# A change to a kernel

A Trainium2 kernel in Tile for eight cores. Each change is traced through the code before it is run; then its result is given, and at the end why.

## The inputs

From the reference program:

~~~python
kernel_name = 'mk_flamingo_gated_d1_seqx_r8_f7473f'
~~~

The reference program's inputs, by name, type and shape, before any split over the cores:

~~~text
x: bfloat16 [8, 256, 128]
ctx_512: bfloat16 [8, 64, 64]
g_xattn: bfloat16 [1]
g_ffn: bfloat16 [1]
L0_xattn_Wk: bfloat16 [128, 128]
L0_xattn_bk: bfloat16 [128]
L0_xattn_Wq: bfloat16 [128, 128]
L0_xattn_bq: bfloat16 [128]
L0_xattn_Wv: bfloat16 [128, 128]
L0_xattn_bv: bfloat16 [128]
L0_xattn_Wck: bfloat16 [64, 128]
L0_xattn_bck: bfloat16 [128]
L0_xattn_Wcq: bfloat16 [128, 128]
L0_xattn_bcq: bfloat16 [128]
L0_xattn_Wcv: bfloat16 [64, 128]
L0_xattn_bcv: bfloat16 [128]
L0_xattn_Wp: bfloat16 [128, 128]
L0_xattn_bp: bfloat16 [128]
L0_ffn_Wr: bfloat16 [128, 8]
L0_ffn_br: bfloat16 [8]
L0_ffn_ln_g: bfloat16 [128]
L0_ffn_ln_b: bfloat16 [128]
L0_ffn_W1: bfloat16 [8, 128, 512]
L0_ffn_b1: bfloat16 [8, 512]
L0_ffn_W2: bfloat16 [8, 512, 128]
L0_ffn_b2: bfloat16 [8, 128]
~~~

## The kernel

This version passes the check below.

~~~python
import numpy as np
from concourse import mybir
F32, F16, B16 = mybir.dt.float32, mybir.dt.float16, mybir.dt.bfloat16
AF, OP = mybir.ActivationFunctionType, mybir.AluOpType
EPS = 1e-5
EPS2 = EPS * EPS / (1.0 + EPS)
CLN = float((1.0 + EPS) ** -0.5)
SHIFT = 3.5
SCALE = float(1.0 / np.sqrt(8.0))
DVE_EXPERTS = (0, 2, 4, 6)
def input_shard_spec():
    s = ("core_a", "core_b", "hbm")
    return {"x": (s, None, None), "ctx_512": (s, None, None)}
def kernel(tc, ins, outs):
    from contextlib import ExitStack
    nc = tc.nc
    V, S, G, T = nc.vector, nc.scalar, nc.gpsimd, nc.tensor
    out = outs[0]
    var = (np.arange(128) // 8) % 4
    cf = np.zeros((128, 32), np.float32)
    for j in range(4):
        cf[:, j] = var == j
    cf[:, 4] = (var == 0) | (var == 1)
    cf[:, 5] = (var == 2) | (var == 3)
    cf[:, 6] = (var == 0) | (var == 2)
    cf[:, 7] = (var == 1) | (var == 3)
    cf[:, 8:16] = np.arange(8)[None]
    cf[:, 16] = -SHIFT
    cf[:, 17] = -0.5
    cf[:, 18] = 0.5
    c16 = np.eye(128, dtype=np.float16)
    cf_d = nc.inline_tensor(cf, name="cf")
    id32_d = nc.inline_tensor(np.eye(128, dtype=np.float32), name="id32")
    c16_d = nc.inline_tensor(c16, name="c16")
    W = {k: ins["L0_xattn_" + k] for k in ("Wk", "Wq", "Wv", "Wck", "Wcq", "Wcv", "Wp")}
    bia = {k: ins["L0_xattn_" + k] for k in ("bk", "bq", "bv", "bck", "bcq", "bcv", "bp")}
    Fn = {k: ins["L0_ffn_" + k] for k in ("Wr", "br", "ln_g", "ln_b", "W1", "b1", "W2", "b2")}
    with ExitStack() as es:
        cp = es.enter_context(tc.sbuf_pool(name="const", bufs=1))
        wk = es.enter_context(tc.sbuf_pool(name="work", bufs=2))
        pp = es.enter_context(tc.sbuf_pool(name="probs", bufs=16))
        hp = es.enter_context(tc.sbuf_pool(name="hid", bufs=4))
        ps = es.enter_context(tc.psum_pool(name="ps", bufs=4))
        pa = es.enter_context(tc.psum_pool(name="pa", bufs=1))
        pe = es.enter_context(tc.psum_pool(name="pe", bufs=2))
        def load(eng, shape, dtype, src, name):
            t = cp.tile(shape, dtype, name=name)
            eng.dma_start(out=t[:], in_=src)
            return t
        SY = nc.sync
        def powr(o, i, eps, col):
            ve = wk.tile([128, 1], F32, name="ve")
            V.tensor_scalar(ve[:], i, eps, None, OP.add)
            G.tensor_tensor(o, ve[:], cst[:, col : col + 1], OP.pow)
        rows = cp.tile([6, 128], B16, name="rows")
        rb = cp.tile([1, 384], B16, name="rb")
        def row(eng, i, n):
            eng.dma_start(out=rows[i : i + 1, :], in_=n[:].unsqueeze(0))
        ms = tc.manual_schedule()
        ms.__enter__()
        x_sb = load(SY, [128, 2, 128], B16, ins["x"][0].rearrange("(t p) c -> p t c", p=128), "x_sb")
        k16 = load(S, [128, 128], F16, c16_d[:, :], "k16")
        row(G, 0, bia["bq"])
        wkk = load(SY, [128, 128], B16, W["Wk"][:, :], "wk")
        cst = load(S, [128, 32], F32, cf_d[:, :], "cst")
        row(G, 1, bia["bk"])
        wq = load(SY, [128, 128], B16, W["Wq"][:, :], "wq")
        row(G, 2, bia["bcq"])
        zf = cp.tile([1, 288], F16, name="zf")
        V.memset(zf[:], 0.0)
        warm = cp.tile([1, 2], F32, name="warm")
        S.activation(warm[:, 0:1], zf[0:1, 0:1], AF.Exp)
        ctx = load(S, [64, 64], B16, ins["ctx_512"][0], "ctx")
        wcq = load(SY, [128, 128], B16, W["Wcq"][:, :], "wcq")
        wck = load(S, [64, 128], B16, W["Wck"][:, :], "wck")
        row(G, 3, bia["bck"])
        wv = load(SY, [128, 128], B16, W["Wv"][:, :], "wv")
        wcv = load(S, [64, 128], B16, W["Wcv"][:, :], "wcv")
        gg = cp.tile([128, 2], B16, name="gg")
        id16 = k16[:]
        ones = cp.tile([1, 128], F16, name="ones")
        V.memset(ones[:], 1.0)
        va = cp.tile([128, 2, 16, 9], F16, name="va")
        V.memset(va[:], 1.0)
        vcx = cp.tile([128, 4, 2, 2, 9], F16, name="vcx")
        V.memset(vcx[:], 0.0)
        V.memset(vcx[0:64, :, :, 0, 8:9], 1.0)
        V.memset(vcx[64:128, :, :, 1, 8:9], 1.0)
        zrow = zf[:]
        st = cp.tile([128, 2, 6], F32, name="st")
        mv = [cp.tile([128, 2], F32, name=f"mv{t}") for t in range(2)]
        rs = [cp.tile([128, 2], F32, name=f"rs{t}") for t in range(2)]
        xn = [cp.tile([128, 128], F16, name=f"xn{t}") for t in range(2)]
        xnT = cp.tile([128, 256], F16, name="xnT")
        for t in range(2):
            V.bn_stats(st[:, t, :], x_sb[:, t, :])
            V.bn_aggr(mv[t][:], st[:, t, :])
            V.tensor_scalar(rs[t][:, 1:2], mv[t][:, 1:2], EPS, None, OP.add)
            G.tensor_tensor(rs[t][:, 0:1], rs[t][:, 1:2], cst[:, 17:18], OP.pow)
        xT_ps = [ps.tile([128, 128], F32, name=f"xT_ps{t}", tag="s") for t in range(2)]
        for t in range(2):
            V.tensor_scalar(xn[t][:], x_sb[:, t, :], mv[t][:, 0:1], rs[t][:, 0:1], OP.subtract, OP.mult)
            T.matmul(xT_ps[t][:], xn[t][:], id16, start=True, stop=True)
            S.copy(xnT[:, t * 128 : t * 128 + 128], xT_ps[t][:])
        rT_ps = pe.tile([128, 6], F32, name="rT_ps", tag="y")
        T.matmul(rT_ps[:, 0:4], rows[0:4, :], id16[0:4, 0:4], start=True, stop=True)
        rowsT = cp.tile([128, 6], F32, name="rowsT")
        S.copy(rowsT[:, 0:4], rT_ps[:, 0:4])
        cT_ps = pe.tile([64, 64], F32, name="cT_ps", tag="y")
        T.matmul(cT_ps[:], ctx[:], id16[0:64, 0:64], start=True, stop=True)
        ctxT = cp.tile([64, 2, 64], B16, name="ctxT")
        S.copy(ctxT[:], cT_ps[:].unsqueeze(1).to_broadcast([64, 2, 64]))
        G.dma_start(out=rb[:, 0:128], in_=bia["bv"][:].unsqueeze(0))
        G.dma_start(out=gg[:, 0:1], in_=ins["g_xattn"][:].unsqueeze(0).to_broadcast([128, 1]))
        G.dma_start(out=rb[:, 128:256], in_=bia["bcv"][:].unsqueeze(0))
        G.dma_start(out=gg[:, 1:2], in_=ins["g_ffn"][:].unsqueeze(0).to_broadcast([128, 1]))
        G.dma_start(out=rb[:, 256:384], in_=bia["bp"][:].unsqueeze(0))
        pbm = cp.tile([128, 8, 4, 8], F16, name="pbm")
        G.memset(pbm[:], 0.0)
        row2 = cp.tile([2, 128], B16, name="row2")
        SY.dma_start(out=row2[0:1, :], in_=Fn["ln_g"][:].unsqueeze(0))
        SY.dma_start(out=row2[1:2, :], in_=Fn["ln_b"][:].unsqueeze(0))
        b2r = load(G, [8, 128], B16, Fn["b2"][:, :], "b2r")
        wp = load(SY, [128, 128], B16, W["Wp"][:, :], "wp")
        wr = load(SY, [128, 8], B16, Fn["Wr"][:, :], "wr")
        brb = load(SY, [128, 8], B16, Fn["br"][:].unsqueeze(0).to_broadcast([128, 8]), "brb")
        id32 = load(SY, [128, 128], F32, id32_d[:, :], "id32")
        b1r = load(SY, [8, 512], B16, Fn["b1"][:, :], "b1r")
        w1 = cp.tile([128, 8, 512], B16, name="w1")
        w2 = cp.tile([128, 8, 4, 128], B16, name="w2")
        for a in range(0, 8, 4):
            SY.dma_start(out=w1[:, a : a + 4, :], in_=Fn["W1"][a : a + 4].rearrange("e d f -> d e f"))
            SY.dma_start(
                out=w2[:, a : a + 4, :, :], in_=Fn["W2"][a : a + 4].rearrange("e (p c) d -> p e c d", c=4)
            )
        qm = [cp.tile([128, 4, 128], F16, name=f"qm{t}") for t in range(2)]
        kT = cp.tile([128, 256], F16, name="kT")
        qcm = cp.tile([128, 2, 256], F16, name="qcm")
        kcm = cp.tile([128, 2, 64], F16, name="kcm")
        def qmask(t, q_ps):
            V.scalar_tensor_tensor(
                qm[t][:], q_ps[:, t * 128 : t * 128 + 128].unsqueeze(1).to_broadcast([128, 4, 128]), rowsT[:, 0:1],
                cst[:, 0:4].unsqueeze(2).to_broadcast([128, 4, 128]), OP.add, OP.mult,
            )
        def proj_qk():
            k_ps = ps.tile([128, 256], F32, name="k_ps", tag="s")
            q_ps = ps.tile([128, 256], F32, name="q_ps", tag="s")
            T.matmul(q_ps[:, 0:128], wq[:], xnT[:, 0:128], start=True, stop=True)
            T.matmul(k_ps[:, 0:128], wkk[:], xnT[:, 0:128], start=True, stop=True)
            T.matmul(k_ps[:, 128:256], wkk[:], xnT[:, 128:256], start=True, stop=True)
            T.matmul(q_ps[:, 128:256], wq[:], xnT[:, 128:256], start=True, stop=True)
            S.activation(kT[:], k_ps[:], AF.Identity, bias=rowsT[:, 1:2])
            return q_ps
        def proj_kc():
            kc_ps = pe.tile([128, 64], F32, name="kc_ps", tag="y")
            T.matmul(kc_ps[:], wck[:], ctxT[:, 0, :], start=True, stop=True)
            V.scalar_tensor_tensor(
                kcm[:], kc_ps[:].unsqueeze(1).to_broadcast([128, 2, 64]), rowsT[:, 3:4],
                cst[:, 6:8].unsqueeze(2).to_broadcast([128, 2, 64]), OP.add, OP.mult,
            )
        def proj_qc():
            qc_ps = ps.tile([128, 256], F32, name="qc_ps", tag="s")
            T.matmul(qc_ps[:], wcq[:], xnT[:], start=True, stop=True)
            V.scalar_tensor_tensor(
                qcm[:], qc_ps[:].unsqueeze(1).to_broadcast([128, 2, 256]), rowsT[:, 2:3],
                cst[:, 4:6].unsqueeze(2).to_broadcast([128, 2, 256]), OP.add, OP.mult,
            )
        def proj_v(kb):
            v_ps = pe.tile([128, 128], F32, name="v_ps", tag="y")
            T.matmul(v_ps[:], ones[:], rb[:, 0:128], start=True, stop=False)
            T.matmul(v_ps[:], xnT[:, kb * 128 : kb * 128 + 128], wv[:], start=False, stop=True)
            V.tensor_copy(va[:, kb, :, 0:8], v_ps[:].rearrange("p (h d) -> p h d", d=8))
        def proj_vc():
            vc_ps = pe.tile([128, 128], F32, name="vc_ps", tag="y")
            T.matmul(vc_ps[:], ones[:], rb[:, 128:256], start=True, stop=False)
            T.matmul(vc_ps[:], ctxT[:].rearrange("c a k -> c (a k)"), wcv[:], start=False, stop=True)
            vcv = vc_ps[:].rearrange("p (ra s d) -> p ra s d", s=2, d=8)
            for s in range(2):
                pr = slice(64 * s, 64 * s + 64)
                V.tensor_copy(vcx[pr, :, :, s, 0:8].rearrange("p r a d -> p (r a) d"), vcv[pr, :, s, :])
        def probs(pairs, diag):
            banks = [ps.tile([128, 512], F32, name="s_ps", tag="s") for _ in pairs]
            for s_ps, (lhsT, rhs) in zip(banks, pairs):
                T.matmul(s_ps[:], lhsT, rhs, start=True, stop=True)
            res = []
            for s_ps in banks:
                p = pp.tile([128, 512], F16, name="p", tag="p")
                S.activation(p[:], s_ps[:], AF.Exp, bias=cst[:, 16:17], scale=SCALE)
                if diag:
                    pv = p[:].rearrange("p (h q) -> p h q", h=4)
                    G.affine_select(pv, pv, [[0, 4], [1, 128]], OP.is_ge, 0.0, base=0, channel_multiplier=-1)
                res.append(p)
            return res
        def sp(t, kb, rr):
            return probs(
                [
                    (
                        kT[32 * r : 32 * r + 32, kb * 128 : kb * 128 + 128],
                        qm[t][32 * r : 32 * r + 32, :, :].rearrange("p j q -> p (j q)"),
                    )
                    for r in rr
                ],
                t == kb,
            )
        def cpr(rr):
            return probs(
                [
                    (
                        kcm[32 * r : 32 * r + 32, :, :].rearrange("p a k -> p (a k)"),
                        qcm[32 * r : 32 * r + 32, :, :].rearrange("p a q -> p (a q)"),
                    )
                    for r in rr
                ],
                False,
            )
        A = [pa.tile([128, 512], F32, name=f"A{t}") for t in range(2)]
        Y = [a[:, 0:288].rearrange("p (h d) -> p h d", d=9) for a in A]
        X2 = [a[:, 256:384] for a in A]
        def yzero(t):
            T.matmul(A[t][:, 0:288], ones[:], zrow, start=True, stop=False, skip_group_check=True)
        def pv_self(t, kb, r, p):
            for j in range(4):
                T.matmul(
                    Y[t][:, 4 * r + j, :], p[:, j * 128 : j * 128 + 128], va[:, kb, 4 * r + j, :],
                    start=False, stop=False, skip_group_check=True,
                )
        def pv_cross(t, r, p):
            for a in range(2):
                i = 16 + 4 * r + 2 * a
                T.matmul(
                    Y[t][:, i : i + 2, :], p[:, a * 256 + t * 128 : a * 256 + t * 128 + 128], vcx[:, r, a, :, :],
                    start=False, stop=False, skip_group_check=True,
                )
        def ynorm(t):
            rz = wk.tile([128, 32], F32, name="rz")
            V.reciprocal(rz[:], Y[t][:, :, 8])
            yn = wk.tile([128, 2, 128], F16, name="yn")
            V.tensor_tensor(
                yn[:].rearrange("p s (h d) -> p (s h) d", d=8), Y[t][:, :, 0:8],
                rz[:].unsqueeze(2).to_broadcast([128, 32, 8]), OP.mult,
            )
            return yn
        def ytrans(t, yn):
            T.matmul(A[t][:, 0:128], yn[:, 0, :], id16, start=True, stop=False, skip_group_check=True)
            T.matmul(A[t][:, 0:128], yn[:, 1, :], id16, start=False, stop=False, skip_group_check=True)
            for lhsT, rhs in ((id16, x_sb[:, t, :]), (ones[:], bpt[:])):
                T.matmul(X2[t], lhsT, rhs, start=False, stop=False, skip_group_check=True)
            yT = wk.tile([128, 128], F16, name="yT")
            if t == 0:
                V.tensor_scalar(yT[:], A[t][:, 0:128], th[:, 0:1], None, OP.mult)
            else:
                S.activation(yT[:], A[t][:, 0:128], AF.Copy, scale=th[:, 0:1])
            return yT
        def yproj(t, yT):
            T.matmul(X2[t], yT[:], wp[:], start=False, stop=False, skip_group_check=True)
        def norm_a(t):
            s6 = wk.tile([128, 6], F32, name="s6")
            m2 = wk.tile([128, 2], F32, name="m2")
            V.bn_stats(s6[:], X2[t])
            V.bn_aggr(m2[:], s6[:])
            r2 = wk.tile([128, 1], F32, name="r2")
            powr(r2[:], m2[:, 1:2], EPS2, 17)
            r1 = wk.tile([128, 2], F32, name="r1")
            powr(r1[:, 0:1], m2[:, 1:2], EPS, 17)
            powr(r1[:, 1:2], m2[:, 1:2], EPS2, 18)
            rho = wk.tile([128, 1], F32, name="rho")
            G.tensor_tensor(rho[:], r1[:, 0:1], r1[:, 1:2], OP.mult)
            return m2, r2, rho
        def norm_b(t, m2, r2):
            z16 = wk.tile([128, 128], F16, name="z16")
            V.tensor_scalar(z16[:], X2[t], m2[:, 0:1], r2[:], OP.subtract, OP.mult)
            T.matmul(A[t][:, 384:512], z16[:], id16, start=False, stop=False, skip_group_check=True)
            z = wk.tile([128, 128], F32, name="z")
            V.tensor_scalar(z[:], X2[t], m2[:, 0:1], r2[:], OP.subtract, OP.mult)
            hT = wk.tile([128, 128], F16, name="hT")
            if t == 0:
                V.tensor_scalar(hT[:], A[t][:, 384:512], lng[:], lnT[:, 1:2], OP.mult, OP.add)
            else:
                S.activation(hT[:], A[t][:, 384:512], AF.Identity, bias=lnT[:, 1:2], scale=lng[:])
            return hT, z
        def zrouter(t, z, between):
            z_ps = pe.tile([128, 136], F32, name="z_ps", tag="y")
            T.transpose(z_ps[:, 0:128], z[:], id32[:])
            zT = wk.tile([128, 128], F32, name="zT")
            S.copy(zT[:], z_ps[:, 0:128])
            mid = between()
            lg_ps = z_ps[:, 128:136]
            T.matmul(lg_ps, zT[:], wr32[:], start=True, stop=True, skip_group_check=True)
            return lg_ps, mid
        def route(t, lg_ps, rho):
            lg = wk.tile([128, 8], F32, name="lg")
            V.scalar_tensor_tensor(lg[:], lg_ps, rho[:], brb[:], OP.mult, OP.add)
            mx = wk.tile([128, 8], F32, name="mx")
            ix = wk.tile([128, 8], mybir.dt.uint32, name="ix")
            V.max(mx[:], lg[:])
            nm = wk.tile([128, 2], F32, name="nm")
            V.tensor_scalar(nm[:, 0:1], mx[:, 0:1], -1.0, None, OP.mult)
            V.max_index(ix[:], mx[:], lg[:])
            V.tensor_copy(nm[:, 1:2], ix[:, 0:1])
            return lg, nm
        def route_b(t, lg, nm):
            ex = wk.tile([128, 8], F32, name="ex")
            sm = wk.tile([128, 1], F32, name="sm")
            S.activation(ex[:], lg[:], AF.Exp, bias=nm[:, 0:1], accum_out=sm[:])
            gt = wk.tile([128, 2], F32, name="gt")
            V.reciprocal(gt[:, 0:1], sm[:])
            V.tensor_scalar(gt[:, 1:2], gt[:, 0:1], th[:, 1:2], None, OP.mult)
            gm = wk.tile([128, 8], F32, name="gm")
            V.tensor_scalar(gm[:], cst[:, 8:16], nm[:, 1:2], gt[:, 1:2], OP.is_equal, OP.mult)
            gm16 = wk.tile([128, 8], F16, name="gm16")
            G.tensor_copy(gm16[:], gm[:])
            return gm, gm16
        def bias2(t, gm16):
            gT_ps = A[t][0:8, 128:256]
            T.matmul(gT_ps, gm16[:], id16, start=False, stop=False, skip_group_check=True)
            gmT = wk.tile([8, 128], F16, name="gmT")
            V.tensor_copy(gmT[:], gT_ps)
            T.matmul(X2[t], gmT[:], b2c[:], start=False, stop=False, skip_group_check=True)
        def up(t, e, hT):
            u = ps.tile([128, 4, 128], F32, name="u", tag="s")
            for c in range(4):
                T.matmul(u[:, c, :], w1[:, e, c:512:4], hT[:], start=True, stop=True)
            h = hp.tile([128, 4, 128], F16, name="h", tag="h")
            if e in DVE_EXPERTS:
                V.tensor_tensor(h[:], u[:], nb16[:, :, e].unsqueeze(2).to_broadcast([128, 4, 128]), OP.max)
            else:
                for c in range(4):
                    S.activation(h[:, c, :], u[:, c, :], AF.Relu, bias=b1T[:, c, e : e + 1])
            return h
        def down(e, h, ye):
            for c in range(4):
                T.matmul(
                    ye[:, e % 4, :], h[:, c, :], w2[:, e, c, :], start=c == 0, stop=c == 3, skip_group_check=True
                )
        def gate_a(t, hf, ye, gm):
            ym = wk.tile([128, 4, 128], F16, name="ym")
            V.tensor_tensor(
                ym[:], ye[:], gm[:, 4 * hf : 4 * hf + 4].unsqueeze(2).to_broadcast([128, 4, 128]), OP.mult
            )
            return ym
        def gate_b(t, ym):
            for e in range(4):
                T.matmul(X2[t], id16, ym[:, e, :], start=False, stop=False, skip_group_check=True)
        def newye():
            return pe.tile([128, 4, 128], F32, name="ye", tag="y")
        def fin(t):
            ot = cp.tile([128, 128], B16, name=f"ot{t}")
            S.copy(ot[:], X2[t])
            return ot
        LO, HI = (0, 1), (2, 3)
        q_ps = proj_qk()
        qmask(0, q_ps)
        proj_kc()
        proj_qc()
        P0 = sp(0, 0, LO)
        ms.__exit__(None, None, None)
        es.enter_context(tc.manual_schedule(engines={mybir.EngineType.PE, mybir.EngineType.Pool}))
        every = [cp.tile([128, 8, 128], B16, name=f"every{t}") for t in range(2)]
        P0 += sp(0, 0, HI)
        proj_v(0)
        proj_vc()
        th = cp.tile([128, 2], F32, name="th")
        S.activation(th[:], gg[:], AF.Tanh)
        bpt = cp.tile([1, 128], F16, name="bpt")
        yzero(0)
        yzero(1)
        PC = cpr(LO)
        qmask(1, q_ps)
        V.tensor_scalar(bpt[:], rb[:, 256:384], th[0:1, 0:1], None, OP.mult)
        for r in LO:
            pv_self(0, 0, r, P0[r])
        proj_v(1)
        PC += cpr(HI)
        cc = es.enter_context(
            tc.collective(replica_groups=[list(range(8))], shared_outs=[every[0][:], every[1][:]], sems=2)
        )
        for r in HI:
            pv_self(0, 0, r, P0[r])
        P11 = sp(1, 1, LO)
        lnT = cp.tile([128, 2], F32, name="lnT")
        ln_ps = pe.tile([128, 2], F32, name="ln_ps", tag="y")
        T.matmul(ln_ps[:], row2[:], id16[0:2, 0:2], start=True, stop=True)
        V.tensor_copy(lnT[:], ln_ps[:])
        wr32 = cp.tile([128, 8], F32, name="wr32")
        G.tensor_copy(wr32[:], wr[:])
        lng = cp.tile([128, 1], F32, name="lng")
        G.tensor_scalar(lng[:], lnT[:, 0:1], CLN, None, OP.mult)
        b1_ps = pe.tile([128, 4, 8], F32, name="b1_ps", tag="y")
        for c in range(4):
            T.matmul(b1_ps[:, c, :], b1r[:, c:512:4], id16[0:8, 0:8], start=True, stop=True)
        b1T = cp.tile([128, 4, 8], F32, name="b1T")
        V.tensor_copy(b1T[:], b1_ps[:])
        for r in range(4):
            pv_cross(0, r, PC[r])
        yn0 = ynorm(0)
        P11 += sp(1, 1, HI)
        nb16 = cp.tile([128, 4, 8], F16, name="nb16")
        G.tensor_scalar(nb16[:], b1T[:], -1.0, None, OP.mult)
        for e in DVE_EXPERTS:
            G.tensor_copy(pbm[:, e, :, e], b1T[:, :, e])
        yT0 = ytrans(0, yn0)
        P10 = sp(1, 0, LO)
        yproj(0, yT0)
        n0 = norm_a(0)
        P10 += sp(1, 0, HI)
        for r in range(4):
            pv_self(1, 1, r, P11[r])
            pv_cross(1, r, PC[r])
        b2_ps = pe.tile([8, 128], F32, name="b2_ps", tag="y")
        T.matmul(b2_ps[:], id16[0:8, 0:8], b2r[:], start=True, stop=False, skip_group_check=True)
        def corr(es_):
            for e in es_:
                for c in range(4):
                    T.matmul(b2_ps[:], pbm[:, e, c, :], w2[:, e, c, :], start=False, stop=False, skip_group_check=True)
        corr((0, 2, 4))
        hT0, z0 = norm_b(0, *n0[:2])
        for r in LO:
            pv_self(1, 0, r, P10[r])
        corr((6,))
        b2c = cp.tile([8, 128], F16, name="b2c")
        V.tensor_copy(b2c[:], b2_ps[:])
        lg0 = zrouter(0, z0, lambda: (up(0, 0, hT0), up(0, 1, hT0)))
        H = dict(enumerate(lg0[1]))
        for r in HI:
            pv_self(1, 0, r, P10[r])
        yn1 = ynorm(1)
        r0 = route(0, lg0[0], n0[2])
        H[2] = up(0, 2, hT0)
        ye = newye()
        down(0, H[0], ye)
        yT1 = ytrans(1, yn1)
        H[3] = up(0, 3, hT0)
        gm0 = route_b(0, *r0)
        down(1, H[1], ye)
        yproj(1, yT1)
        n1 = norm_a(1)
        H[4] = up(0, 4, hT0)
        down(2, H[2], ye)
        H[5] = up(0, 5, hT0)
        down(3, H[3], ye)
        ym0 = gate_a(0, 0, ye, gm0[0])
        bias2(0, gm0[1])
        H[6] = up(0, 6, hT0)
        hT1, z1 = norm_b(1, *n1[:2])
        gate_b(0, ym0)
        ye = newye()
        down(4, H[4], ye)
        down(5, H[5], ye)
        lg1 = zrouter(1, z1, lambda: (up(0, 7, hT0), up(1, 0, hT1)))
        H[7], H[8] = lg1[1]
        r1 = route(1, lg1[0], n1[2])
        down(6, H[6], ye)
        H[9] = up(1, 1, hT1)
        gm1 = route_b(1, *r1)
        down(7, H[7], ye)
        ym1 = gate_a(0, 1, ye, gm0[0])
        H[10] = up(1, 2, hT1)
        ye = newye()
        down(0, H[8], ye)
        gate_b(0, ym1)
        o0 = fin(0)
        cc.remote_dma_broadcast_einops(every[0][:], o0[:], remote_sem=cc.sems[0], repeat="R p f -> S p R f")
        H[11] = up(1, 3, hT1)
        down(1, H[9], ye)
        bias2(1, gm1[1])
        H[12] = up(1, 4, hT1)
        down(2, H[10], ye)
        H[13] = up(1, 5, hT1)
        down(3, H[11], ye)
        ym2 = gate_a(1, 0, ye, gm1[0])
        H[14] = up(1, 6, hT1)
        ye = newye()
        down(4, H[12], ye)
        H[15] = up(1, 7, hT1)
        gate_b(1, ym2)
        down(5, H[13], ye)
        down(6, H[14], ye)
        down(7, H[15], ye)
        gate_b(1, gate_a(1, 1, ye, gm1[0]))
        o1 = fin(1)
        cc.remote_dma_broadcast_einops(every[1][:], o1[:], remote_sem=cc.sems[1], repeat="R p f -> S p R f")
        for t in range(2):
            cc.wait_inc(cc.sems[t], 16, acquire=[every[t][:]])
            SY.dma_start(
                out=out[:, t * 128 : t * 128 + 128, :].rearrange("r p c -> p r c"), in_=every[t][:]
            )
~~~

## The check

Each version is built for the chip and then run in the instruction-level simulator with its race detector on. The run must end, and the outputs must be finite and agree with the reference within bounds. A version can fail by a data race, a semaphore race, a deadlock, NaN or inf, wrong values, a read of memory that it has not written, or a refusal by the build. The simulator fills memory that was never written with NaN and refuses most reads of bytes that still belong to an earlier tile. Tile gives a tile its slot at its first write; tiles of one tag take their slots in the order in which the code first writes them, while other ready work may be reordered; a deadlock over slots is found when the kernel is built. The race detector takes semaphore waits and drains, with what follows from them, as order. Queue order serves between TensorE's matmuls and transposes, except in the row-tile case below; on another engine it does not order a compute instruction's write after an earlier compute instruction's read, whatever the distance. It also counts as data races, when nothing orders them, two engines on one PSUM bank and 32-partition quadrant, reads included; two matmuls from different row tiles of one tiling mode into one bank and quadrant; and two Pool instructions in which different Q7 cores both read or both write the same 16 partitions, the cores being counted from each operand's start partition. A wait on an engine's compute instruction covers its earlier compute instructions. Most reads of SBUF or PSUM bytes last written under another tensor's name are refused, padding included.

## Change 1, to the kernel above

~~~diff
--- before.py
+++ after.py
@@ -26,9 +26,9 @@
     cf[:, 7] = (var == 1) | (var == 3)
     cf[:, 8:16] = np.arange(8)[None]
     cf[:, 16] = -SHIFT
-    cf[:, 17] = -0.5
-    cf[:, 18] = 0.5
     c16 = np.eye(128, dtype=np.float16)
+    sel = np.kron(np.eye(4), np.ones((1, 128))).astype(np.float16)
+    sel_d = nc.inline_tensor(sel, name="sel")
     cf_d = nc.inline_tensor(cf, name="cf")
     id32_d = nc.inline_tensor(np.eye(128, dtype=np.float32), name="id32")
     c16_d = nc.inline_tensor(c16, name="c16")
@@ -51,7 +51,7 @@
         def powr(o, i, eps, col):
             ve = wk.tile([128, 1], F32, name="ve")
             V.tensor_scalar(ve[:], i, eps, None, OP.add)
-            G.tensor_tensor(o, ve[:], cst[:, col : col + 1], OP.pow)
+            G.tensor_tensor(o, ve[:], half[:, col : col + 1], OP.pow)
         rows = cp.tile([6, 128], B16, name="rows")
         rb = cp.tile([1, 384], B16, name="rb")
         def row(eng, i, n):
@@ -66,6 +66,9 @@
         row(G, 1, bia["bk"])
         wq = load(SY, [128, 128], B16, W["Wq"][:, :], "wq")
         row(G, 2, bia["bcq"])
+        half = cp.tile([128, 2], F32, name="half")
+        V.memset(half[:, 0:1], -0.5)
+        V.memset(half[:, 1:2], 0.5)
         zf = cp.tile([1, 288], F16, name="zf")
         V.memset(zf[:], 0.0)
         warm = cp.tile([1, 2], F32, name="warm")
@@ -96,16 +99,38 @@
             V.bn_stats(st[:, t, :], x_sb[:, t, :])
             V.bn_aggr(mv[t][:], st[:, t, :])
             V.tensor_scalar(rs[t][:, 1:2], mv[t][:, 1:2], EPS, None, OP.add)
-            G.tensor_tensor(rs[t][:, 0:1], rs[t][:, 1:2], cst[:, 17:18], OP.pow)
-        xT_ps = [ps.tile([128, 128], F32, name=f"xT_ps{t}", tag="s") for t in range(2)]
-        for t in range(2):
-            V.tensor_scalar(xn[t][:], x_sb[:, t, :], mv[t][:, 0:1], rs[t][:, 0:1], OP.subtract, OP.mult)
-            T.matmul(xT_ps[t][:], xn[t][:], id16, start=True, stop=True)
-            S.copy(xnT[:, t * 128 : t * 128 + 128], xT_ps[t][:])
+            G.tensor_tensor(rs[t][:, 0:1], rs[t][:, 1:2], half[:, 0:1], OP.pow)
         rT_ps = pe.tile([128, 6], F32, name="rT_ps", tag="y")
         T.matmul(rT_ps[:, 0:4], rows[0:4, :], id16[0:4, 0:4], start=True, stop=True)
         rowsT = cp.tile([128, 6], F32, name="rowsT")
         S.copy(rowsT[:, 0:4], rT_ps[:, 0:4])
+        qm = [cp.tile([128, 4, 128], F16, name=f"qm{t}") for t in range(2)]
+        kT = cp.tile([128, 256], F16, name="kT")
+        qcm = cp.tile([128, 2, 256], F16, name="qcm")
+        kcm = cp.tile([128, 2, 64], F16, name="kcm")
+        for t in range(2):
+            V.tensor_scalar(xn[t][:], x_sb[:, t, :], mv[t][:, 0:1], rs[t][:, 0:1], OP.subtract, OP.mult)
+        def xpose(t):
+            xT_ps = ps.tile([128, 128], F32, name=f"xT_ps{t}", tag="s")
+            T.matmul(xT_ps[:], xn[t][:], id16, start=True, stop=True)
+            S.copy(xnT[:, t * 128 : t * 128 + 128], xT_ps[:])
+        def proj_qk(t):
+            c = slice(t * 128, t * 128 + 128)
+            q_ps = ps.tile([128, 128], F32, name="q_ps", tag="s")
+            k_ps = ps.tile([128, 128], F32, name="k_ps", tag="s")
+            T.matmul(q_ps[:], wq[:], xnT[:, c], start=True, stop=True)
+            T.matmul(k_ps[:], wkk[:], xnT[:, c], start=True, stop=True)
+            S.activation(kT[:, c], k_ps[:], AF.Identity, bias=rowsT[:, 1:2])
+            return q_ps
+        def qmask(t, q_ps):
+            V.scalar_tensor_tensor(
+                qm[t][:], q_ps[:].unsqueeze(1).to_broadcast([128, 4, 128]), rowsT[:, 0:1],
+                cst[:, 0:4].unsqueeze(2).to_broadcast([128, 4, 128]), OP.add, OP.mult,
+            )
+        xpose(0)
+        q0_ps = proj_qk(0)
+        qmask(0, q0_ps)
+        xpose(1)
         cT_ps = pe.tile([64, 64], F32, name="cT_ps", tag="y")
         T.matmul(cT_ps[:], ctx[:], id16[0:64, 0:64], start=True, stop=True)
         ctxT = cp.tile([64, 2, 64], B16, name="ctxT")
@@ -125,6 +150,7 @@
         wr = load(SY, [128, 8], B16, Fn["Wr"][:, :], "wr")
         brb = load(SY, [128, 8], B16, Fn["br"][:].unsqueeze(0).to_broadcast([128, 8]), "brb")
         id32 = load(SY, [128, 128], F32, id32_d[:, :], "id32")
+        sel4 = load(SY, [4, 512], F16, sel_d[:, :], "sel4")
         b1r = load(SY, [8, 512], B16, Fn["b1"][:, :], "b1r")
         w1 = cp.tile([128, 8, 512], B16, name="w1")
         w2 = cp.tile([128, 8, 4, 128], B16, name="w2")
@@ -133,24 +159,6 @@
             SY.dma_start(
                 out=w2[:, a : a + 4, :, :], in_=Fn["W2"][a : a + 4].rearrange("e (p c) d -> p e c d", c=4)
             )
-        qm = [cp.tile([128, 4, 128], F16, name=f"qm{t}") for t in range(2)]
-        kT = cp.tile([128, 256], F16, name="kT")
-        qcm = cp.tile([128, 2, 256], F16, name="qcm")
-        kcm = cp.tile([128, 2, 64], F16, name="kcm")
-        def qmask(t, q_ps):
-            V.scalar_tensor_tensor(
-                qm[t][:], q_ps[:, t * 128 : t * 128 + 128].unsqueeze(1).to_broadcast([128, 4, 128]), rowsT[:, 0:1],
-                cst[:, 0:4].unsqueeze(2).to_broadcast([128, 4, 128]), OP.add, OP.mult,
-            )
-        def proj_qk():
-            k_ps = ps.tile([128, 256], F32, name="k_ps", tag="s")
-            q_ps = ps.tile([128, 256], F32, name="q_ps", tag="s")
-            T.matmul(q_ps[:, 0:128], wq[:], xnT[:, 0:128], start=True, stop=True)
-            T.matmul(k_ps[:, 0:128], wkk[:], xnT[:, 0:128], start=True, stop=True)
-            T.matmul(k_ps[:, 128:256], wkk[:], xnT[:, 128:256], start=True, stop=True)
-            T.matmul(q_ps[:, 128:256], wq[:], xnT[:, 128:256], start=True, stop=True)
-            S.activation(kT[:], k_ps[:], AF.Identity, bias=rowsT[:, 1:2])
-            return q_ps
         def proj_kc():
             kc_ps = pe.tile([128, 64], F32, name="kc_ps", tag="y")
             T.matmul(kc_ps[:], wck[:], ctxT[:, 0, :], start=True, stop=True)
@@ -159,11 +167,14 @@
                 cst[:, 6:8].unsqueeze(2).to_broadcast([128, 2, 64]), OP.add, OP.mult,
             )
         def proj_qc():
-            qc_ps = ps.tile([128, 256], F32, name="qc_ps", tag="s")
+            qc_ps = pe.tile([128, 256], F32, name="qc_ps", tag="y")
             T.matmul(qc_ps[:], wcq[:], xnT[:], start=True, stop=True)
+            return qc_ps
+        def qcmask(t, qc_ps):
+            c = slice(t * 128, t * 128 + 128)
             V.scalar_tensor_tensor(
-                qcm[:], qc_ps[:].unsqueeze(1).to_broadcast([128, 2, 256]), rowsT[:, 2:3],
-                cst[:, 4:6].unsqueeze(2).to_broadcast([128, 2, 256]), OP.add, OP.mult,
+                qcm[:, :, c], qc_ps[:, c].unsqueeze(1).to_broadcast([128, 2, 128]), rowsT[:, 2:3],
+                cst[:, 4:6].unsqueeze(2).to_broadcast([128, 2, 128]), OP.add, OP.mult,
             )
         def proj_v(kb):
             v_ps = pe.tile([128, 128], F32, name="v_ps", tag="y")
@@ -202,17 +213,21 @@
                 ],
                 t == kb,
             )
-        def cpr(rr):
-            return probs(
-                [
-                    (
+        def cpr(t):
+            res = []
+            for rr in ((0, 1), (2, 3)):
+                s_ps = ps.tile([128, 512], F32, name="s_ps", tag="s")
+                for i, r in enumerate(rr):
+                    T.matmul(
+                        s_ps[:, 256 * i : 256 * i + 256],
                         kcm[32 * r : 32 * r + 32, :, :].rearrange("p a k -> p (a k)"),
-                        qcm[32 * r : 32 * r + 32, :, :].rearrange("p a q -> p (a q)"),
+                        qcm[32 * r : 32 * r + 32, :, t * 128 : t * 128 + 128],
+                        start=True, stop=True,
                     )
-                    for r in rr
-                ],
-                False,
-            )
+                p = pp.tile([128, 512], F16, name="p", tag="p")
+                S.activation(p[:], s_ps[:], AF.Exp, bias=cst[:, 16:17], scale=SCALE)
+                res.append(p)
+            return res
         A = [pa.tile([128, 512], F32, name=f"A{t}") for t in range(2)]
         Y = [a[:, 0:288].rearrange("p (h d) -> p h d", d=9) for a in A]
         X2 = [a[:, 256:384] for a in A]
@@ -224,20 +239,22 @@
                     Y[t][:, 4 * r + j, :], p[:, j * 128 : j * 128 + 128], va[:, kb, 4 * r + j, :],
                     start=False, stop=False, skip_group_check=True,
                 )
-        def pv_cross(t, r, p):
-            for a in range(2):
-                i = 16 + 4 * r + 2 * a
-                T.matmul(
-                    Y[t][:, i : i + 2, :], p[:, a * 256 + t * 128 : a * 256 + t * 128 + 128], vcx[:, r, a, :, :],
-                    start=False, stop=False, skip_group_check=True,
-                )
+        def pv_cross(t, P):
+            for r in range(4):
+                for a in range(2):
+                    i = 16 + 4 * r + 2 * a
+                    o = 256 * (r % 2) + 128 * a
+                    T.matmul(
+                        Y[t][:, i : i + 2, :], P[r // 2][:, o : o + 128], vcx[:, r, a, :, :],
+                        start=False, stop=False, skip_group_check=True,
+                    )
         def ynorm(t):
-            rz = wk.tile([128, 32], F32, name="rz")
-            V.reciprocal(rz[:], Y[t][:, :, 8])
+            zc = wk.tile([128, 32], F32, name="zc")
+            V.tensor_copy(zc[:], Y[t][:, :, 8])
             yn = wk.tile([128, 2, 128], F16, name="yn")
             V.tensor_tensor(
                 yn[:].rearrange("p s (h d) -> p (s h) d", d=8), Y[t][:, :, 0:8],
-                rz[:].unsqueeze(2).to_broadcast([128, 32, 8]), OP.mult,
+                zc[:].unsqueeze(2).to_broadcast([128, 32, 8]), OP.divide,
             )
             return yn
         def ytrans(t, yn):
@@ -259,10 +276,10 @@
             V.bn_stats(s6[:], X2[t])
             V.bn_aggr(m2[:], s6[:])
             r2 = wk.tile([128, 1], F32, name="r2")
-            powr(r2[:], m2[:, 1:2], EPS2, 17)
+            powr(r2[:], m2[:, 1:2], EPS2, 0)
             r1 = wk.tile([128, 2], F32, name="r1")
-            powr(r1[:, 0:1], m2[:, 1:2], EPS, 17)
-            powr(r1[:, 1:2], m2[:, 1:2], EPS2, 18)
+            powr(r1[:, 0:1], m2[:, 1:2], EPS, 0)
+            powr(r1[:, 1:2], m2[:, 1:2], EPS2, 1)
             rho = wk.tile([128, 1], F32, name="rho")
             G.tensor_tensor(rho[:], r1[:, 0:1], r1[:, 1:2], OP.mult)
             return m2, r2, rho
@@ -307,10 +324,10 @@
             V.tensor_scalar(gt[:, 1:2], gt[:, 0:1], th[:, 1:2], None, OP.mult)
             gm = wk.tile([128, 8], F32, name="gm")
             V.tensor_scalar(gm[:], cst[:, 8:16], nm[:, 1:2], gt[:, 1:2], OP.is_equal, OP.mult)
+            return gm
+        def bias2(t, gm):
             gm16 = wk.tile([128, 8], F16, name="gm16")
             G.tensor_copy(gm16[:], gm[:])
-            return gm, gm16
-        def bias2(t, gm16):
             gT_ps = A[t][0:8, 128:256]
             T.matmul(gT_ps, gm16[:], id16, start=False, stop=False, skip_group_check=True)
             gmT = wk.tile([8, 128], F16, name="gmT")
@@ -318,14 +335,16 @@
             T.matmul(X2[t], gmT[:], b2c[:], start=False, stop=False, skip_group_check=True)
         def up(t, e, hT):
             u = ps.tile([128, 4, 128], F32, name="u", tag="s")
+            h = hp.tile([128, 4, 128], F16, name="h", tag="h")
+            dve = e in DVE_EXPERTS
+            if not dve:
+                T.matmul(u[:], b1q[:, e // 2, :], sel4[:], start=True, stop=False, skip_group_check=True)
             for c in range(4):
-                T.matmul(u[:, c, :], w1[:, e, c:512:4], hT[:], start=True, stop=True)
-            h = hp.tile([128, 4, 128], F16, name="h", tag="h")
-            if e in DVE_EXPERTS:
+                T.matmul(u[:, c, :], w1[:, e, c:512:4], hT[:], start=dve, stop=True, skip_group_check=True)
+            if dve:
                 V.tensor_tensor(h[:], u[:], nb16[:, :, e].unsqueeze(2).to_broadcast([128, 4, 128]), OP.max)
             else:
-                for c in range(4):
-                    S.activation(h[:, c, :], u[:, c, :], AF.Relu, bias=b1T[:, c, e : e + 1])
+                S.activation(h[:], u[:], AF.Relu)
             return h
         def down(e, h, ye):
             for c in range(4):
@@ -348,81 +367,84 @@
             S.copy(ot[:], X2[t])
             return ot
         LO, HI = (0, 1), (2, 3)
-        q_ps = proj_qk()
-        qmask(0, q_ps)
+        P0 = sp(0, 0, LO)
         proj_kc()
-        proj_qc()
-        P0 = sp(0, 0, LO)
+        qc_ps = proj_qc()
+        qcmask(0, qc_ps)
+        P0 += sp(0, 0, HI)
+        q1_ps = proj_qk(1)
         ms.__exit__(None, None, None)
         es.enter_context(tc.manual_schedule(engines={mybir.EngineType.PE, mybir.EngineType.Pool}))
         every = [cp.tile([128, 8, 128], B16, name=f"every{t}") for t in range(2)]
-        P0 += sp(0, 0, HI)
+        C0 = cpr(0)
         proj_v(0)
         proj_vc()
+        qmask(1, q1_ps)
+        qcmask(1, qc_ps)
         th = cp.tile([128, 2], F32, name="th")
         S.activation(th[:], gg[:], AF.Tanh)
         bpt = cp.tile([1, 128], F16, name="bpt")
         yzero(0)
         yzero(1)
-        PC = cpr(LO)
-        qmask(1, q_ps)
-        V.tensor_scalar(bpt[:], rb[:, 256:384], th[0:1, 0:1], None, OP.mult)
-        for r in LO:
-            pv_self(0, 0, r, P0[r])
-        proj_v(1)
-        PC += cpr(HI)
-        cc = es.enter_context(
-            tc.collective(replica_groups=[list(range(8))], shared_outs=[every[0][:], every[1][:]], sems=2)
-        )
-        for r in HI:
-            pv_self(0, 0, r, P0[r])
-        P11 = sp(1, 1, LO)
         lnT = cp.tile([128, 2], F32, name="lnT")
         ln_ps = pe.tile([128, 2], F32, name="ln_ps", tag="y")
         T.matmul(ln_ps[:], row2[:], id16[0:2, 0:2], start=True, stop=True)
         V.tensor_copy(lnT[:], ln_ps[:])
-        wr32 = cp.tile([128, 8], F32, name="wr32")
-        G.tensor_copy(wr32[:], wr[:])
-        lng = cp.tile([128, 1], F32, name="lng")
-        G.tensor_scalar(lng[:], lnT[:, 0:1], CLN, None, OP.mult)
         b1_ps = pe.tile([128, 4, 8], F32, name="b1_ps", tag="y")
         for c in range(4):
             T.matmul(b1_ps[:, c, :], b1r[:, c:512:4], id16[0:8, 0:8], start=True, stop=True)
-        b1T = cp.tile([128, 4, 8], F32, name="b1T")
+        b1T = cp.tile([128, 4, 8], F16, name="b1T")
         V.tensor_copy(b1T[:], b1_ps[:])
-        for r in range(4):
-            pv_cross(0, r, PC[r])
+        V.tensor_scalar(bpt[:], rb[:, 256:384], th[0:1, 0:1], None, OP.mult)
+        for r in LO:
+            pv_self(0, 0, r, P0[r])
+        P11 = sp(1, 1, LO)
+        for r in HI:
+            pv_self(0, 0, r, P0[r])
+        pv_cross(0, C0)
         yn0 = ynorm(0)
         P11 += sp(1, 1, HI)
+        cc = es.enter_context(
+            tc.collective(replica_groups=[list(range(8))], shared_outs=[every[0][:], every[1][:]], sems=2)
+        )
+        proj_v(1)
+        b1q_ps = pe.tile([4, 4, 128], F32, name="b1q_ps", tag="y")
+        for i in range(4):
+            T.matmul(b1q_ps[:, i, :], b1T[:, :, 2 * i + 1], id16, start=True, stop=True)
+        b1q = cp.tile([4, 4, 128], F16, name="b1q")
+        V.tensor_copy(b1q[:], b1q_ps[:])
+        yT0 = ytrans(0, yn0)
+        P10 = sp(1, 0, LO)
+        yproj(0, yT0)
+        n0 = norm_a(0)
         nb16 = cp.tile([128, 4, 8], F16, name="nb16")
         G.tensor_scalar(nb16[:], b1T[:], -1.0, None, OP.mult)
         for e in DVE_EXPERTS:
             G.tensor_copy(pbm[:, e, :, e], b1T[:, :, e])
-        yT0 = ytrans(0, yn0)
-        P10 = sp(1, 0, LO)
-        yproj(0, yT0)
-        n0 = norm_a(0)
+        lng = cp.tile([128, 1], F32, name="lng")
+        G.tensor_scalar(lng[:], lnT[:, 0:1], CLN, None, OP.mult)
+        wr32 = cp.tile([128, 8], F32, name="wr32")
+        G.tensor_copy(wr32[:], wr[:])
         P10 += sp(1, 0, HI)
         for r in range(4):
             pv_self(1, 1, r, P11[r])
-            pv_cross(1, r, PC[r])
+        C1 = cpr(1)
         b2_ps = pe.tile([8, 128], F32, name="b2_ps", tag="y")
         T.matmul(b2_ps[:], id16[0:8, 0:8], b2r[:], start=True, stop=False, skip_group_check=True)
         def corr(es_):
             for e in es_:
                 for c in range(4):
                     T.matmul(b2_ps[:], pbm[:, e, c, :], w2[:, e, c, :], start=False, stop=False, skip_group_check=True)
-        corr((0, 2, 4))
+        corr((0, 2))
         hT0, z0 = norm_b(0, *n0[:2])
-        for r in LO:
+        for r in range(4):
             pv_self(1, 0, r, P10[r])
-        corr((6,))
+        corr((4, 6))
         b2c = cp.tile([8, 128], F16, name="b2c")
         V.tensor_copy(b2c[:], b2_ps[:])
         lg0 = zrouter(0, z0, lambda: (up(0, 0, hT0), up(0, 1, hT0)))
         H = dict(enumerate(lg0[1]))
-        for r in HI:
-            pv_self(1, 0, r, P10[r])
+        pv_cross(1, C1)
         yn1 = ynorm(1)
         r0 = route(0, lg0[0], n0[2])
         H[2] = up(0, 2, hT0)
@@ -438,8 +460,7 @@
         down(2, H[2], ye)
         H[5] = up(0, 5, hT0)
         down(3, H[3], ye)
-        ym0 = gate_a(0, 0, ye, gm0[0])
-        bias2(0, gm0[1])
+        ym0 = gate_a(0, 0, ye, gm0)
         H[6] = up(0, 6, hT0)
         hT1, z1 = norm_b(1, *n1[:2])
         gate_b(0, ym0)
@@ -453,30 +474,31 @@
         H[9] = up(1, 1, hT1)
         gm1 = route_b(1, *r1)
         down(7, H[7], ye)
-        ym1 = gate_a(0, 1, ye, gm0[0])
+        ym1 = gate_a(0, 1, ye, gm0)
         H[10] = up(1, 2, hT1)
         ye = newye()
         down(0, H[8], ye)
+        bias2(0, gm0)
         gate_b(0, ym1)
         o0 = fin(0)
         cc.remote_dma_broadcast_einops(every[0][:], o0[:], remote_sem=cc.sems[0], repeat="R p f -> S p R f")
         H[11] = up(1, 3, hT1)
         down(1, H[9], ye)
-        bias2(1, gm1[1])
         H[12] = up(1, 4, hT1)
         down(2, H[10], ye)
         H[13] = up(1, 5, hT1)
         down(3, H[11], ye)
-        ym2 = gate_a(1, 0, ye, gm1[0])
+        ym2 = gate_a(1, 0, ye, gm1)
         H[14] = up(1, 6, hT1)
         ye = newye()
         down(4, H[12], ye)
         H[15] = up(1, 7, hT1)
+        bias2(1, gm1)
         gate_b(1, ym2)
         down(5, H[13], ye)
         down(6, H[14], ye)
         down(7, H[15], ye)
-        gate_b(1, gate_a(1, 1, ye, gm1[0]))
+        gate_b(1, gate_a(1, 1, ye, gm1))
         o1 = fin(1)
         cc.remote_dma_broadcast_einops(every[1][:], o1[:], remote_sem=cc.sems[1], repeat="R p f -> S p R f")
         for t in range(2):
~~~

### Trace

1. The hunks, in order.
- cf columns 17 and 18 go; a DRAM constant `sel` [4, 512] F16 is added.
- `powr` and the first norm read a new SBUF tile `half` [128, 2], set by two V memsets.
- `rT_ps` (pe, tag y) moves ahead. `xpose(t)` and `proj_qk(t)` replace the joint loop; xT, q and k are [128, 128] tiles of ps tag s. qm, kT, qcm and kcm are declared earlier.
- `sel4` is loaded on SY.
- `qc_ps` moves from ps to pe, and its mask is split by t.
- `cpr(t)` puts two r blocks in one ps bank as two 256-column halves, with one exp for both.
- `pv_cross(t, P)` re-indexes to match.
- `ynorm` copies the denominators and divides.
- `bias2` now makes gm16 itself.
- `up` adds the bias by a K=4 matmul with `b1q` and `sel4`, with one Relu for the bank.
- The main order changes: b1T becomes F16, `b1q` is added, and cross, corr, bias2 and collective setup move.

2. `half`. Does any reader still want cst 17 or 18? The calls now pass 0, 0 and 1, and `half[:, 0:1]` is -0.5, `half[:, 1:2]` is 0.5. Both memsets are issued before the first `G.tensor_tensor(rs[t][:, 0:1], ...)`, and Tile makes the cross-engine wait. Operands are SBUF, legal for Pool. Columns 0:17 of cst are still loaded. Closed.

3. Slots of ps tag s (4) in the first section. First writes: xT0, q0, k0, xT1, then s, s for `sp(0,0,LO)`. The fifth needs xT0 released (S.copy, earlier), the sixth needs q0 released (`qmask(0, q0_ps)`, earlier on V). HI takes k0's and xT1's slots, released by the kT activation and the second copy. q1 and k1 take the LO banks after their exps. Each release is written before its taker, so in-order engines do not cycle. kT columns 0:128 are written before `sp(0, 0, LO)`, and columns 128:256 by `proj_qk(1)` before `sp(1, 1, LO)`.

4. Slots of pe tag y (2): rT, cT, kc, qc, v(0), vc. vc may take qc's slot or v(0)'s; the last reader of qc, `qcmask(1, qc_ps)`, is written after `proj_vc()`. Is that a deadlock? By then only PE and Pool are in manual order. qcmask(1) is V work that needs only qc_ps, rowsT and cst, all earlier, so it may be scheduled while the vc matmul waits. It depends on nothing of vc. Then ln, b1, v(1), b1q and b2 each follow a copy of the tile two back. No cycle.

5. `cpr(0)`, by hand. rr = (0, 1): one `s_ps` tile of 512 fp32, exactly one 2 KiB bank. i=0, r=0: lhsT `kcm[0:32]` as [32, 128], rhs `qcm[0:32, :, 0:128]` as 256 columns, output `s_ps[:, 0:256]` on all 128 partitions. i=1, r=1: lhsT `kcm[32:64]`, rhs `qcm[32:64, ...]`, output `s_ps[:, 256:512]`, again all 128 partitions. The row tile comes from the operands' SBUF start partition, so the first is at row 0 and the second at row 32, both K=32, M=128: one tiling mode, two row tiles. The columns are disjoint, so values do not overlap. The second `start=True` clears has_written bits of the bank but not data, and nothing accumulates afterwards, so the values would be right if the two ran apart.

6. Does anything order those two matmuls? They are adjacent on TensorE and neither reads the other's output. The Trainium skill's PSUM page says different row tiles are not able to access the same bank at the same time and leaves synchronization to software, measuring error 1004 when they do at 4 or more fp32 columns per matmul; here there are 256 each. Its TensorE page says matmuls with distinct row groups run concurrently, starting about 4 ns apart. The check states that TensorE queue order does not serve across row tiles. Tile gives two TensorE instructions queue order only. No wait falls between i=0 and i=1: the only semaphore-bearing reader, the exp, comes after both.

7. Was this so before? The old `probs` made `banks = [ps.tile(...) for _ in pairs]`, one bank per r, so row 0 and row 32 landed in different banks. The new version merges them. rr = (2, 3) repeats it with rows 64 and 96, and `cpr(1)` does it twice more: four banks in all.

8. `pv_cross` index: r=3, a=1 reads P[1] columns 256+128=384 to 512, matching i=1, a=1 of the [2, 128] query block. `qcm[:, :, c]` for t=1 is written by qcmask(1) before `cpr(1)`. Values agree.

9. `up`: b1q[c, i, p] = b1T[p, c, 2i+1]; e odd gives e // 2 = i. `sel` row c is one over columns 128c to 128c+128, so u[p, c, q] gets b1 of expert e. The K=4 matmul starts the bank, and the K=128 ones add with start False. The K=4 matmul is a 32-row tile, the others fill the array; that is another tiling mode, not two row tiles of one mode. F16 against B16 costs little rounding. For even e, start=True per c writes disjoint column blocks without later accumulation. Closed.

10. `ynorm`: `zc` is SBUF and Y is the single PSUM input, so one tensor from PSUM. Divide replaces reciprocal and multiply. bias2: A columns 128:256 had bits cleared by ytrans's `start=True`, so `gT_ps` with start False overwrites. gm0 and gm1 occupy the two `gm` slots and only two are made. `bias2(0, gm0)` precedes `fin(0)`, `bias2(1, gm1)` precedes `fin(1)`. gm16 is copied on Pool from SBUF. Closed.

11. Forecast. Slots, operands and arithmetic hold. The fault is in `cpr`: `s_ps[:, 256 * i : 256 * i + 256]` for i=0 and 1 is written from row tiles 32 apart into one bank and all four quadrants, with nothing between. It stands on every schedule, since PE order is manual and the pair is adjacent, and it is met first in `cpr(0)`. The expected result is a PSUM data race.

Verdict before the run: it fails with a data race (chance of passing: 4 in 100).

### Result

The version failed with a data race.

~~~text
concourse.bass_interp.WorkerRaceCondition: Worker process crashed during simulation: 1 (exit code 1), 2 (exit code 1), 3 (exit code 1), 4 (exit code 1), 5 (exit code 1), 6 (exit code 1), 7 (exit code 1), 8 (exit code 1)
Worker 1 raised bass_rust.PsumBankConflict: PSUM bank conflict (core 0): PE WRITE(s_ps_270) and the earlier PE WRITE(s_ps_270) both use PSUM bank 2, partitions 0-31, and nothing orders them: the earlier instruction is PE instruction #30 and engine PE is only synchronized with PE instructions through #22. PSUM collision: two Tensor Engine matmuls from different row tiles (stationary operands at SBUF partitions 0 and 32, tiling mode 32x128) write the same PSUM bank quadrant (partitions 0-127 and 0-127) without ordering. The PE array runs different row tiles of one tiling mode concurrently; on tr [cut]
Prior Instruction I-271 :  PE Matmult wait:S[Activation_88]>=9 out=[dt.float32@s_ps_270_set:[[512, 128], [1, 256]]] in=[dt.float16@qcm_182_set:[[512, 32], [256, 2], [1, 128]], dt.float16@kcm_183_set:[[128, 32], [1, 128]]] start_tensor_calc=True stop_tensor_calc=True tile_size=(32, 128) tile_position=(0, 0) ldweights=False  layer=timed_kernel
Current Instruction I-272 :  PE Matmult out=[dt.float32@s_ps_270_set+256:[[512, 128], [1, 256]]] in=[dt.float16@qcm_182_set+16384:[[512, 32], [256, 2], [1, 128]], dt.float16@kcm_183_set+4096:[[128, 32], [1, 128]]] start_tensor_calc=True stop_tensor_calc=True tile_size=(32, 128) tile_position=(32, 0) ldweights=False  update:S[PE_88]+=2 layer=timed_kernel
Prior Instruction Traceback:
File "kernel.py", line 379, in kernel
C0 = cpr(0)
File "kernel.py", line 221, in cpr
T.matmul(
~~~

## Trying a fix

Step 6 already found this fault. The message, cut at its end, names I-271 and I-272 of `C0 = cpr(0)`: stationary operands at SBUF partitions 0 and 32, mode 32x128, both writing `s_ps_270` in bank 2. A repair gives each `r` its own bank in both `cpr` calls.

~~~diff
--- before.py
+++ after.py
@@ -217,14 +217,16 @@
             res = []
             for rr in ((0, 1), (2, 3)):
-                s_ps = ps.tile([128, 512], F32, name="s_ps", tag="s")
+                p = pp.tile([128, 512], F16, name="p", tag="p")
                 for i, r in enumerate(rr):
+                    s_ps = ps.tile([128, 256], F32, name="s_ps", tag="s")
                     T.matmul(
-                        s_ps[:, 256 * i : 256 * i + 256],
+                        s_ps[:],
                         kcm[32 * r : 32 * r + 32, :, :].rearrange("p a k -> p (a k)"),
                         qcm[32 * r : 32 * r + 32, :, t * 128 : t * 128 + 128],
                         start=True, stop=True,
                     )
-                p = pp.tile([128, 512], F16, name="p", tag="p")
-                S.activation(p[:], s_ps[:], AF.Exp, bias=cst[:, 16:17], scale=SCALE)
+                    S.activation(
+                        p[:, 256 * i : 256 * i + 256], s_ps[:], AF.Exp, bias=cst[:, 16:17], scale=SCALE
+                    )
                 res.append(p)
             return res
~~~

Neighbouring row tiles now write different banks, and a reused bank waits for its exp. `p` keeps its layout and count of 16, so `pv_cross` still fits. The new risk is slots: `cpr(0)` takes four of tag s and may need the bank of `q1_ps`, which `qmask(1, q1_ps)` frees although written later; it depends on nothing in `cpr`, so no cycle is expected. A numeric fault or a race in the rest of the change could still be hidden. Chance of passing: 85 in 100.

The patched version stopped with an error in the simulator.

~~~text
concourse.bass_interp.WorkerFailure: Worker process crashed during simulation: 1 (exit code 1), 2 (exit code 1), 3 (exit code 1), 4 (exit code 1), 5 (exit code 1), 6 (exit code 1), 7 (exit code 1), 8 (exit code 1)
Worker 1 raised NotImplementedError: DVE TensorTensor wait:S[DVE_88]>=28 out=[dt.float16@yn_348_set:[[256, 128], [1, 256]]] in=[dt.float32@A0_232_set:[[512, 128], [9, 32], [1, 8]], dt.float32@zc_346_set:[[32, 128], [1, 32], [0, 8]]] op=AluOpType.divide  update:S[DVE_88]++1 layer=timed_kernel: divide has no VectorE implementation on trn2 (neuron-cc rejects it); use GpSimd
(The other workers' errors are in this exception's `raised`, and on stderr.)
~~~

### A second try, on top of the first

The first fault is gone: the run passed both matmul pairs of `cpr(0)` and now shows one that the race hid. The message names the DVE TensorTensor that writes `yn_348_set` from `A0_232_set` and `zc_346_set` with `AluOpType.divide`, which has no VectorE implementation on trn2. That is `OP.divide` in `ynorm(0)`, the first call; `ynorm(1)` would meet it too. Step 10 passed it by counting PSUM inputs only. The change set it off by replacing `V.reciprocal` and `OP.mult`. The message's advice to use GpSimd does not fit these operands, since `Y[t]` lies in PSUM, which Pool cannot access. A repair needs a quotient on the Vector engine: the reciprocal of column 8 into `zc`, then a multiply. No other printed line uses `OP.divide`.

~~~diff
--- before.py
+++ after.py
@@ -253,9 +253,9 @@
         def ynorm(t):
             zc = wk.tile([128, 32], F32, name="zc")
-            V.tensor_copy(zc[:], Y[t][:, :, 8])
+            V.reciprocal(zc[:], Y[t][:, :, 8])
             yn = wk.tile([128, 2, 128], F16, name="yn")
             V.tensor_tensor(
                 yn[:].rearrange("p s (h d) -> p (s h) d", d=8), Y[t][:, :, 0:8],
-                zc[:].unsqueeze(2).to_broadcast([128, 32, 8]), OP.divide,
+                zc[:].unsqueeze(2).to_broadcast([128, 32, 8]), OP.mult,
             )
             return yn
~~~

Both instructions have the operands and operations of the version that passed, so `ynorm` returns the same quotient, and no tile or slot is added. `zc` has the shape that `rz` had. What remains is what the stop hid: the bias matmul of `up` with `b1q` and `sel4`, the later `bias2`, and the broadcasts. Read by hand these agree, and the patch does not touch them, so the residual risk is moderate to small. Chance of passing: 88 in 100.

The patched version passed the check.

The patched version passed in the simulator, with no run on a chip: the pairs of both `cpr` calls and both `ynorm` calls stand. The patches cure both faults and add no ordering between the matmuls. The second try says that a repair needs a quotient on the Vector engine. That may be too strict: a copy of the PSUM operand to SBUF would put it where Pool can read it, but a divide on Pool was not tried. Given up are the single exp for two r blocks, now two of 256 columns each, and the divide. The K=4 bias of `up` and the moved `bias2` passed as part of the whole, not proven alone.

## Why change 1 failed

The rule is in the Trainium skill's PSUM page: different row tiles of one tiling mode may not write one bank and quadrant at once, and software has to keep them apart. By the check, TensorE queue order does not do so. Before the change `probs` took one `ps.tile` per r, so neighbouring row tiles wrote different banks.

The second rule concerns the operation: the Vector engine has no divide between two tensors on trn2, and Pool cannot read PSUM. So the quotient of a PSUM operand is taken here by a reciprocal and a multiply, as `ynorm` had it.

The first fault is real on a chip too: the PSUM page measures error 1004 for such writes at 4 or more fp32 columns, and here there are 256. The second is a refusal: by the message the compiler rejects that divide.

The trace in hindsight. The forecast was right. Steps 5 and 6 decided it: the row positions 0 and 32, the shared bank, and no wait between the two matmuls. Step 7 names the old protection correctly, and its count of four banks holds, two per `cpr` call. Step 10 is wrong where it closes `ynorm`: it counts the PSUM inputs and does not ask whether the Vector engine has `OP.divide`. Step 11's "Slots, operands and arithmetic hold" is too wide for the same reason. The first run did not show this, since it stopped in `cpr(0)`, before `ynorm(0)`. Step 9's K=4 bias matmul was reached only in the patched version, which passed with those lines unchanged.

To carry over. When a change packs outputs of matmuls whose operands start at different SBUF partition groups into one PSUM bank and quadrant, check each operand's row tile: disjoint columns and TensorE queue order do not keep two row tiles of one tiling mode apart. When it swaps an operation, check also that the engine has the new one.
